# A change to a kernel

A Trainium2 kernel in raw Bass. Each change is traced through the code before it is run; then its result is given, and at the end why.

## The inputs

From the reference program:

~~~python
kernel_name = 'mk_adaln_d1_jaxref_r8_e04ca5'
~~~

The reference program's inputs, by name, type and shape:

~~~text
L0_attn_x: float32 [8, 256, 256]
L0_attn_qkv_w: float32 [768, 256]
L0_attn_proj_w: float32 [256, 256]
L0_attn_proj_b: float32 [256]
L0_ffn_gate_w: float32 [16, 256]
L0_ffn_w1: bfloat16 [16, 176, 256]
L0_ffn_w2: bfloat16 [16, 256, 176]
L0_ffn_w3: bfloat16 [16, 176, 256]
L0_ffn_sw1: bfloat16 [352, 256]
L0_ffn_sw2: bfloat16 [256, 352]
L0_ffn_sw3: bfloat16 [352, 256]
L0_c: float32 [8, 256]
L0_wmod: float32 [256, 1536]
~~~

## The kernel

This version passes the check below. Parts that the changes do not touch are left out, as marked.

~~~python
from contextlib import ExitStack
import concourse.bass as bass
import numpy as np
from concourse import mybir
F32 = mybir.dt.float32
I32 = mybir.dt.int32
BF16 = mybir.dt.bfloat16
ALU = mybir.AluOpType
ACT = mybir.ActivationFunctionType
AX = mybir.AxisListType
B, N, D = 8, 256, 256
T = B * N
P = 128
C = D // P
TT = T // P
U = N // P
HEADS, HD, WIN = 32, 8, 8
QB = 16
KB = 2 * QB
GH = 8
OC = GH * HD
G = D // OC
BL = P // QB
NBLK = G * GH
PADN = WIN + N + WIN
EPS = 1e-5
E, I, SI, TOPK = 16, 176, 352, 2
IH = I // 2
SK = -(-SI // P)
PARTS = 3
PB = 32 * PARTS
NS = (T * TOPK + E * (P - 1)) // P
RING = 4
GT = 4
GROUPS = TT // GT
STAGE = 2 * C * 6 * D
REST = C * E * SI - STAGE
ROUND = (0, TT - 3 * U, TT)
ROUNDS = len(ROUND) - 1
MOST = max(z - a for a, z in zip(ROUND, ROUND[1:]))
ZEROED = 6
AHEAD = 2
NONE = 8192
FC = {}
# ... lines 45 to 49 left out
FCW = _w
BCW = P + U * BL * QB + 2 * P
def build(nc, x, wqkvT, projT, proj_b, cT, wmod, gateT, w13T, w2T, sw13T, sw2T, cf, cb, out):
    ctx = ExitStack()
    with ctx:
        def sb(name, shape, dt=F32):
            return ctx.enter_context(nc.sbuf_tensor(name, shape, dt))
        def sem(name):
            return ctx.enter_context(nc.semaphore(name))
        class Region:
            def __init__(self, tensor):
                self.tensor, self.at = tensor, 0
            def take(self, pattern, shape, dt=F32):
                n = int(np.prod([v for v in shape])) * (2 if dt == BF16 else 4) // 4
                v = self.tensor[:, self.at:self.at + n]
                self.at += n
                assert self.at <= self.tensor.shape[1]
                if dt != F32:
                    v = v.bitcast(dt)
                if len(shape) == 1:
                    return v
                names = pattern.split()
                return v.rearrange(f"p ({pattern}) -> p {pattern}", **dict(zip(names[1:], shape[1:])))
# ... lines 73 to 78 left out
        last = Region(second_region)
# ... lines 80 to 83 left out
        xs = sb("xs", [P, TT, D])
# ... lines 85 to 98 left out
        gbb = sb("gbb", [P, B, D])
        bst2 = sb("bst2", [P, U, 6])
        mv2 = sb("mv2", [P, U, 2])
        ve2 = sb("ve2", [P, U])
        rstd2s = sb("rstd2s", [P, U])
        bst = sb("bst", [P, U, 6])
        mv = sb("mv", [P, U, 2])
        ve = sb("ve", [P, U])
        rstd = sb("rstd", [P, U])
        xn = attn.take("u d", (U, D,))
        hT = attn.take("c n", (C, N,))
        region = sb("region", [P, 12288])
        at = C * GH * N
        qbd = region[:, 0:at].rearrange("p (c h n) -> p c h n", c=C, h=GH)
        kT = attn.take("c n", (C, PADN,))
        qT = attn.take("c n", (C, N,))
        vS = attn.take("u d", (U, D,))
        S = region[:, at:at + 2048].rearrange("p (u g q) -> p u g q", u=U, g=GH)
        PT = region[:, at + 2048:at + 4096].rearrange("p (u g q) -> p u g q", u=U, g=GH)
# ... lines 118 to 124 left out
        OT = attn.take("u c t", (U, C, P,))
        ao = attn.take("u d", (U, D,))
        h2 = sb("h2", [P, U, D])
        hx = sb("hx", [P, TT, D])
        gws = sb("gws", [P, C, E])
# ... lines 130 to 167 left out
        nhalf = cft[:, FC["nhalf"][0]:FC["nhalf"][1]]
# ... lines 169 to 171 left out
        before = cbt[:, BCW - 2 * P:BCW - P]
        onesb = cbt[:, BCW - P:BCW]
        addmask = cbt[:, P:P + U * BL * QB].rearrange("p (u x q) -> p u x q", u=U, q=2 * QB)
        bank = [ctx.enter_context(nc.psum_tensor(f"bank{i}", [P, 1024], F32)) for i in range(4)]
        SP = [bank[0], bank[1]]
        SPV = [SP[u][:, :].rearrange("p (x h y t) -> p x h y t", x=BL // 2, h=GH, y=2) for u in range(U)]
        ZP = [bank[2][:, u * 512:u * 512 + D].rearrange("p (c t) -> p c t", c=C) for u in range(U)]
        SM = [bank[2][:, u * 512 + D:u * 512 + 2 * D].rearrange("p (c t) -> p c t", c=C) for u in range(U)]
        M0 = bank[3][:, 0:512]
        M1 = bank[3][:, 512:1024]
        M = [M0, M1]
        MB = [M[u][:, 0:C * P].rearrange("p (c t) -> p c t", c=C) for u in range(U)]
        LG = M1[:, C * P:C * P + U * E].rearrange("p (u e) -> p u e", u=U)
        def SA(n):
            return bank[n % 2][:, 0:GT * P]
        def SB(n):
            return bank[n % 2][:, 512:512 + GT * P]
        UPS = 3
        def UP(s):
            k = s % UPS
            return bank[k // 2][:, (k % 2) * 512:(k % 2) * 512 + 2 * I]
        RTP = bank[1][:, 512:512 + C * P]
        def HT(s):
            return bank[2][0:IH, (s % 2) * 512:(s % 2) * 512 + 2 * P].rearrange("p (k t) -> p k t", t=P)
        def YP(s):
            return bank[3][:, (s % 2) * 512:(s % 2) * 512 + D]
        ranks = M0[:, C * P:C * P + (MOST + 1) * E]
        sitting = bank[2][:, 512:512 + 2 * NS]
        vd = nc.dram_tensor("vd", [2, PADN, D], F32, kind="Internal").ap()
        moddram = nc.dram_tensor("moddram", [B, 6 * D], F32, kind="Internal").ap()
        hslots = nc.dram_tensor("hslots", [NS * P, D], F32, kind="Internal").ap()
        hslots_t = hslots.rearrange("(s p) d -> p s d", p=P)
        yrows = nc.dram_tensor("yrows", [TOPK * T, D], F32, kind="Internal").ap()
        l2_st, l2_mv, l2_ve, l2_rs, l2_xn, l2_mu, l2_h = (sem("l2_" + n) for n in (
            "st", "mv", "ve", "rs", "xn", "mu", "h"))
        xT_p, xT_s, lg_p, lg_s = (sem(n) for n in ("xT_p", "xT_s", "lg_p", "lg_s"))
        ld_g, ld_sw, ld_w2, ld_ew, w_s = (sem(n) for n in ("ld_g", "ld_sw", "ld_w2", "ld_ew", "w_s"))
        su_p, su_s, su_m, sy_p, sy_s, sh_s = (sem("s" + n) for n in ("u_p", "u_s", "u_m", "y_p", "y_s", "h_s"))
        rt, ohb_s, rank_p, rank_s, pos_s, gate_s, row_w = (sem(n) for n in (
            "rt", "ohb_s", "rank_p", "rank_s", "pos_s", "gate_s", "row_w"))
        row_z = sem("row_z")
        val_s, slot_p, who_s, exp_s = (sem(n) for n in ("val_s", "slot_p", "who_s", "exp_s"))
        up_p, silu_s, hid_s, ht_p, ht_s, y_p = (sem("m_" + n) for n in ("up", "silu", "hid", "ht", "hts", "y"))
        ld_pb = sem("ld_pb")
        rT_p, rT_s, yo_s = (sem(n) for n in ("rT_p", "rT_s", "yo_s"))
        fetch = [sem(f"fetch{k}") for k in range(RING)]
        put = [sem(f"put{k}") for k in range(RING)]
        ld_y = [sem(f"ld_y{k}") for k in range(B)]
        f_a, f_b, f_c, f_d = (sem("f_" + n) for n in "abcd")
        ld_c, ld_w = (sem("ld_" + n) for n in ("c", "w"))
        ld_x = [sem(f"ld_x{k}") for k in range(B)]
        ld_wm = [sem(f"ld_wm{k}") for k in range(3)]
        mod_c = sem("mod_c")
        c_exp, c_den, c_inv, c_silu = (sem("c_" + n) for n in ("exp", "den", "inv", "silu"))
        mod_p, mod_r, g_sgn, g_abs, g_fin, modT_p, modT_s, mod_st, mod_ld, ld_gb = (sem(n) for n in (
            "mod_p", "mod_r", "g_sgn", "g_abs", "g_fin", "modT_p", "modT_s", "mod_st", "mod_ld", "ld_gb"))
        pads, v_z, q_e, v_w, v_e, pb_s = (sem(n) for n in ("pads", "v_z", "q_e", "v_w", "v_e", "pb_s"))
        ln_st, ln_mv, ln_ve, ln_rs, ln_xn = (sem("ln_" + n) for n in ("st", "mv", "ve", "rs", "xn"))
        hT_p, hT_s, q_p, q_s, k_p, k_s, v_p, v_s = (sem(n) for n in (
            "hT_p", "hT_s", "q_p", "q_s", "k_p", "k_s", "v_p", "v_s"))
        s_p, s_m, s_t, s_mx, s_sub = (sem("s_" + n) for n in ("p", "m", "t", "mx", "sub"))
        pt_p, pt_s, z_p, z_r, o_s, pr_p, ga_s, x1_s = (sem(n) for n in (
            "pt_p", "pt_s", "z_p", "z_r", "o_s", "pr_p", "ga_s", "x1_s"))
        st_out = sem("st_out")
        block = ctx.enter_context(nc.Block())
        def wait(eng, s, v):
            if not (isinstance(v, int) and v <= 0):
                eng.wait_ge(s, v)
        def over(main):
            for it in range(B):
                main(it, it == 0, min(2, B - 1 - it))
        x_t = x.rearrange("(t p) d -> p t d", p=P)
        @block.sync
        def _(sp):
            sp.dma_start(cts[:, :, :], cT.rearrange("(c p) b -> p c b", p=P)).then_inc(ld_c, 16)
            wmod_t = wmod.rearrange("(c p) n -> p c n", p=P)
            def load_wmod(k):
                sp.dma_start(wms[:, :, k * 512:(k + 1) * 512], wmod_t[:, :, k * 512:(k + 1) * 512]).then_inc(ld_wm[k], 16)
            def load_x(b):
                sp.dma_start(xs[:, U * b:U * b + U, :], x_t[:, U * b:U * b + U, :]).then_inc(ld_x[b], 16)
            load_wmod(0)
            load_x(0)
# ... lines 254 to 260 left out
            def spread_q(b):
                wait(sp, q_s, b + 1)
                wait(sp, s_p, U * b)
                for h in range(GH):
                    sp.dma_start(qbd[h:P:GH, :, h, :], qT[h:P:GH, :, :]).then_inc(q_e, 16)
            def values_out(b):
                wait(sp, v_s, b + 1)
                wait(sp, v_e, 16 * G * (b - 1))
                sp.dma_start(vd[b % 2, WIN:WIN + N].rearrange("(u p) d -> p u d", p=P), vS[:, :, :]).then_inc(v_w, 16)
            def values_in(b):
                wait(sp, v_w, 16 * (b + 1))
                wait(sp, z_p, U * b)
                for o in range(G):
                    rows = vd[b % 2, :, OC * o:OC * (o + 1)]
                    sp.dma_start(vbd[KB * o:KB * (o + 1), :, o, :],
                                 bass.AP(rows.tensor, rows.offset, [[D, KB], [QB * D, N // QB], [1, OC]])).then_inc(v_e, 16)
            def modulation(b):
                wait(sp, l2_h, b - 1)
                wait(sp, mod_ld, 16 * b)
                sp.dma_start(modb[:, b % 2, :], moddram[b, 2 * D:5 * D].partition_broadcast(P)).then_inc(mod_ld, 16)
# ... lines 281 to 300 left out
            def load_rows(s):
                if s == 0:
                    sp.wait_ge(row_w, 16 * TOPK * TT)
                if s == 0:
                    sp.wait_ge(su_m, SK * AHEAD)
                wait(sp, rT_p, s - RING + 1)
                sp.dma_start(rows[:, s % RING, :], hslots[P * s:P * s + P]).then_inc(fetch[s % RING], 16)
# ... lines 308 to 317 left out
            for b in range(B):
                sp.wait_ge(f_d, b + 1)
                sp.dma_start(out_t[b], xs[:, U * b:U * b + U, :]).then_inc(st_out, 16)
            sp.wait_ge(st_out, 16 * B)
        @block.gpsimd
        def _(gp):
# ... lines 324 to 336 left out
            def load_shared():
                gp.dma_start(sw13[:, :, :], sw13T).then_inc(ld_sw, 16)
                gp.dma_start(sw2[:, :, :], sw2T).then_inc(ld_sw, 16)
            def load_second(k):
                for e in range(0, E, E // 2):
                    gp.dma_start(w2[:, k, e:e + E // 2, :], w2T[:, k, e:e + E // 2, :]).then_inc(ld_w2, 16)
            gp.wait_ge(ld_w, 64)
            def rstd1(b):
                wait(gp, ln_ve, b + 1)
                gp.tensor_tensor(rstd[:, :], ve[:, :], nhalf, ALU.pow).then_inc(ln_rs, 1)
            def rstd2(b):
                wait(gp, l2_ve, b + 1)
                gp.tensor_tensor(rstd2s[:, :], ve2[:, :], nhalf, ALU.pow).then_inc(l2_rs, 1)
            def modulated(b):
                wait(gp, l2_xn, b + 1)
                wait(gp, mod_ld, 16 * (b + 1))
                gp.tensor_tensor(h2[:, :, :], h2[:, :, :],
                                 modb[:, b % 2, 2 * D:3 * D].unsqueeze(1).to_broadcast([P, U, D]), ALU.mult).then_inc(l2_mu, 1)
                wait(gp, l2_mu, b + 1)
                gp.tensor_tensor(hx[:, U * b:U * b + U, :], h2[:, :, :],
                                 modb[:, b % 2, D:2 * D].unsqueeze(1).to_broadcast([P, U, D]), ALU.add).then_inc(l2_h, 1)
            def place_rows(r, i):
                if i == 0:
                    gp.wait_ge(pos_s, r + 1)
                k, t = divmod(i, ROUND[r + 1] - ROUND[r])
                t += ROUND[r]
                gp.indirect_dma_start(hslots, bass.IndirectOffsetOnAxis(ap=posi[:, 0, k * TT + t:k * TT + t + 1], axis=0),
                                      hx[:, t, :], None).then_inc(row_w, 16)
            def main(it, first, after):
                if not first:
                    rstd2(it - 1)
                if after > 1:
                    rstd1(it + 2)
                if not first:
                    modulated(it - 1)
                if it == 0:
# ... lines 373 to 379 left out
            FIRST = 4
# ... lines 381 to 388 left out
            def give(s):
                if s == 0:
                    gp.wait_ge(who_s, 2)
                wait(gp, yo_s, s + 1)
                gp.indirect_dma_start(yrows, bass.IndirectOffsetOnAxis(ap=sloti[:, s:s + 1], axis=0),
                                      yo[:, s % RING, :], None, bounds_check=TOPK * T - 1,
                                      oob_is_err=False).then_inc(put[s % RING], 16)
            for s in range(NS):
                give(s)
            for b in range(B):
                gp.wait_ge(f_b, b + 1)
                v = yk[:, 0, U * b:U * b + U, :]
                gp.tensor_tensor(v, v, gbb[:, b, :].unsqueeze(1).to_broadcast([P, U, D]),
                                 ALU.mult).then_inc(f_c, 1)
        @block.scalar
        def _(act):
            act.dma_start(cft[:, :], cf).then_inc(ld_w, 16)
            act.dma_start(wqkv[:, :, :], wqkvT.rearrange("(c p) n -> p c n", p=P)).then_inc(ld_w, 16)
            act.wait_ge(ld_c, 16)
            act.activation(csig[:, :, :], cts[:, :, :], ACT.Exp, scale=-1.0).then_inc(c_exp, 1)
            act.dma_start(cbt[:, :], cb).then_inc(ld_w, 16)
            act.dma_start(wpj[:, :, :], projT.rearrange("(c p) n -> p c n", p=P)).then_inc(ld_w, 16)
# ... lines 411 to 413 left out
            act.dma_start(gws[:, :, :], gateT.rearrange("(c p) e -> p c e", p=P)).then_inc(ld_g, 16)
            def scaled_h(b):
                wait(act, hT_p, b + 1)
                if b == 0:
                    act.wait_ge(modT_s, 1)
                for c in range(C):
                    last = act.activation(hT[:, c, :], M0[:, c * N:(c + 1) * N], ACT.Identity,
                                          scale=modT[:, 2 + c, b:b + 1], bias=modT[:, c, b:b + 1])
                last.then_inc(hT_s, 1)
            def keep_q(b):
                wait(act, q_p, b + 1)
                wait(act, q_e, 16 * GH * b)
                act.activation(qT[:, :, :].rearrange("p c n -> p (c n)"), M1, ACT.Copy).then_inc(q_s, 1)
            def keep_k(b):
                wait(act, k_p, b + 1)
                if b == 0:
                    act.wait_ge(pads, 2)
                wait(act, s_p, U * b)
                act.activation(kT[:, :, WIN:WIN + N], M0.rearrange("p (c n) -> p c n", c=C), ACT.Copy).then_inc(k_s, 1)
            def keep_v(b):
                wait(act, v_p, b + 1)
                wait(act, v_w, 16 * b)
                act.activation(vS[:, :, :].rearrange("p u d -> p (u d)"), M1, ACT.Copy).then_inc(v_s, 1)
            def turned_h(b):
                wait(act, xT_p, b + 1)
                if b == 0:
                    act.wait_ge(mod_st, 16)
                for u in range(U):
                    t = U * b + u
                    last = act.activation(xT[:, :, t * P:(t + 1) * P], MB[u], ACT.Copy)
                last.then_inc(xT_s, 1)
            def gate_exp(b):
                wait(act, lg_p, b + 1)
                act.activation(score[:, U * b:U * b + U, :], LG, ACT.Exp, scale=-1.0).then_inc(lg_s, 1)
            def exponent(it, u):
                n = U * it + u
                wait(act, pt_p, n + 1)
                wait(act, z_p, n - U + 1)
                act.activation(PT[:, u].rearrange("p h q -> p (h q)"), SP[u][:, :], ACT.Exp).then_inc(pt_s, 1)
            def main(it, first, after):
                if after:
                    scaled_h(it + 1)
                    keep_q(it + 1)
                exponent(it, 0)
                if after:
                    keep_k(it + 1)
                exponent(it, 1)
                if after:
                    keep_v(it + 1)
                if not first:
                    turned_h(it - 1)
                    gate_exp(it - 1)
                if it == 0:
                    act.wait_ge(pads, 7)
                if it < ZEROED:
                    a, z = it * NS // ZEROED, (it + 1) * NS // ZEROED
                    act.dma_start(hslots_t[:, a:z], zeros[:, :].unsqueeze(1).to_broadcast([P, z - a, D])).then_inc(row_z, 16)
                if it == 1:
                    act.wait_ge(mod_p, 3)
                    act.dma_start(staged[:, :], w13T[:, 0:STAGE]).then_inc(ld_ew, 16)
            scaled_h(0)
            keep_q(0)
            keep_k(0)
            keep_v(0)
            over(main)
            def silu_g(n):
                p = SI - (SK - 1) * P if n % SK == SK - 1 else P
                wait(act, su_p, n + 1)
                wait(act, su_m, n - 1)
                act.activation(act_g[0:p, n % 2, :], SA(n)[0:p], ACT.Silu).then_inc(su_s, 1)
            w13f = region[:, 0:C * E * SI]
            def widen(at, n, k, of):
                m = n // of
                act.activation(w13f[:, at + k * m:at + (k + 1) * m], staged[:, k * m:(k + 1) * m],
                               ACT.Copy).then_inc(w_s, 1)
            silu_g(0)
            turned_h(B - 1)
            silu_g(1)
            gate_exp(B - 1)
            silu_g(2)
            act.wait_ge(z_p, TT)
            act.wait_ge(ld_ew, 16)
            for n in range(3, SK * AHEAD):
                silu_g(n)
                widen(0, STAGE, n - 3, 3)
# ... lines 499 to 503 left out
            def silu(s):
                wait(act, up_p, s + 1)
                wait(act, hid_s, s - 1)
                act.activation(act_s[:, s % 2, :], UP(s)[:, 0:I], ACT.Silu).then_inc(silu_s, 1)
            def turned_hidden(s):
                wait(act, ht_p, s + 1)
                wait(act, y_p, s - 1)
                act.activation(hT2[0:IH, s % 2], HT(s), ACT.Copy).then_inc(ht_s, 1)
            def result(s):
                wait(act, y_p, s + 1)
                wait(act, put[s % RING], 16 * (s // RING))
                act.activation(yo[:, s % RING, :], YP(s), ACT.Copy).then_inc(yo_s, 1)
# ... lines 516 to 524 left out
            def scaled_y(b):
                act.wait_ge(ld_y[b], 16 * TOPK)
                if b == 0:
                    act.wait_ge(gate_s, 1)
                for u in range(U):
                    last = act.activation(yk[:, 0, U * b + u], yk[:, 0, U * b + u], ACT.Copy,
                                          scale=gatew[:, 0, U * b + u:U * b + u + 1])
                last.then_inc(f_a, 1)
            for n in range(SK * AHEAD, SK * GROUPS):
# ... lines 534 to 536 left out
            for b in range(SK * (GROUPS - AHEAD) - 2, B):
                scaled_y(b)
        @block.vector
        def _(dve):
            def stats(xt, k):
                for u in range(U):
                    last = dve.bn_stats(bst[:, u], xt(u))
                last.then_inc(ln_st, 1)
                wait(dve, ln_st, k)
                for u in range(U):
                    last = dve.bn_aggr(mv[:, u], bst[:, u])
                last.then_inc(ln_mv, 1)
                wait(dve, ln_mv, k)
                dve.tensor_scalar(ve[:, :], mv[:, :, 1], EPS, None, ALU.add).then_inc(ln_ve, 1)
            def ln1_stats(b):
                dve.wait_ge(ld_x[b], 16)
                stats(lambda u: xs[:, U * b + u, :], b + 1)
            def ln1_apply(b):
                wait(dve, ln_rs, b + 1)
                wait(dve, hT_p, b)
                for u in range(U):
                    last = dve.tensor_scalar(xn[:, u], xs[:, U * b + u, :], mv[:, u, 0:1], rstd[:, u:u + 1],
                                             ALU.subtract, ALU.mult)
                last.then_inc(ln_xn, 1)
            dve.wait_ge(c_exp, 1)
            dve.tensor_scalar(csig[:, :, :], csig[:, :, :], 1.0, None, ALU.add).then_inc(c_den, 1)
            dve.wait_ge(c_den, 1)
            dve.reciprocal(csig[:, :, :], csig[:, :, :]).then_inc(c_inv, 1)
            dve.wait_ge(c_inv, 1)
            dve.tensor_tensor(cts[:, :, :], cts[:, :, :], csig[:, :, :], ALU.mult).then_inc(c_silu, 1)
            dve.wait_ge(mod_p, 1)
            dve.tensor_copy(modrow[:, 0:D], bank[0][0:B, 0:D])
            dve.tensor_scalar(modrow[:, D:2 * D], bank[0][0:B, D:2 * D], 1.0, None, ALU.add).then_inc(mod_c, 1)
            ln1_stats(0)
            ln1_apply(0)
            dve.wait_ge(modT_p, 1)
            dve.tensor_copy(modT[:, :, :], M1[:, 0:4 * B]).then_inc(modT_s, 1)
            ln1_stats(1)
            ln1_apply(1)
            dve.wait_ge(mod_p, 3)
            dve.tensor_copy(modrow[:, 2 * D:4 * D], bank[0][0:B, 512:1024])
            dve.tensor_scalar(modrow[:, 4 * D:5 * D], bank[1][0:B, 0:D], 1.0, None, ALU.add)
            dve.tensor_copy(modrow[:, 5 * D:6 * D], bank[1][0:B, D:2 * D]).then_inc(mod_r, 1)
            dve.wait_ge(mod_r, 1)
            for i, k in enumerate((2, 5)):
                g = modrow[:, k * D:(k + 1) * D]
                dve.tensor_scalar(gtmp[:, i], g, 0.0, 2.0, ALU.is_ge, ALU.mult)
                last = dve.scalar_tensor_tensor(gtmp[:, 2 + i], g, -1.0, g, ALU.mult, ALU.max)
            last.then_inc(g_sgn, 1)
            dve.wait_ge(g_sgn, 1)
            dve.tensor_scalar(gtmp[:, 0:2], gtmp[:, 0:2], -1.0, None, ALU.add)
            dve.tensor_scalar(gtmp[:, 2:4], gtmp[:, 2:4], 0.25, None, ALU.max).then_inc(g_abs, 1)
            dve.wait_ge(g_abs, 1)
            for i, k in enumerate((2, 5)):
                last = dve.tensor_tensor(modrow[:, k * D:(k + 1) * D], gtmp[:, i], gtmp[:, 2 + i], ALU.mult)
            last.then_inc(g_fin, 1)
            def by_window(it, u):
                n = U * it + u
                wait(dve, s_p, n + 1)
                wait(dve, pt_p, n - U + 1)
                dve.tensor_tensor(S[:, u].rearrange("p g (m t) -> p (g m) t", t=QB),
                                  SP[u][:, :].rearrange("p (m t) -> p m t", t=QB),
                                  window.unsqueeze(1).to_broadcast([P, BL * GH, QB]), ALU.mult).then_inc(s_m, 1)
            def turn_s(it, u):
                n = U * it + u
                wait(dve, s_m, n + 1)
                wait(dve, z_p, n - U + 1)
                dve.transpose(PT[:, u].rearrange("p g q -> p (g q)"),
                              S[:, u].rearrange("p g q -> p (g q)")).then_inc(s_t, 1)
            def less_maximum(it, u):
                n = U * it + u
                wait(dve, s_t, n + 1)
                sv = PT[:, u].rearrange("p g (k j) -> p (g k) j", j=KB)
                dve.tensor_reduce(mx[:, u], sv, AX.X, ALU.max).then_inc(s_mx, 1)
                wait(dve, s_mx, n + 1)
                dve.tensor_tensor(S[:, u].rearrange("p g (k j) -> p (g k) j", j=KB), sv,
                                  mx[:, u, :].unsqueeze(2).to_broadcast([P, NBLK, KB]), ALU.subtract).then_inc(s_sub, 1)
            def over_sum(it, u):
                n = U * it + u
                wait(dve, z_p, n + 1)
                dve.reciprocal(rsum[:, u], SM[u]).then_inc(z_r, 1)
                wait(dve, z_r, n + 1)
                wait(dve, pr_p, n - U + 1)
                dve.tensor_tensor(OT[:, u], ZP[u], rsum[:, u], ALU.mult).then_inc(o_s, 1)
            def residual(it, u):
                n = U * it + u
                wait(dve, pr_p, n + 1)
                wait(dve, mod_ld, 16 * (it + 1))
                dve.tensor_tensor(ao[:, u], SP[u][:, 512:512 + D], modb[:, it % 2, 0:D], ALU.mult).then_inc(ga_s, 1)
                wait(dve, ga_s, n + 1)
                dve.tensor_tensor(xs[:, n, :], xs[:, n, :], ao[:, u], ALU.add).then_inc(x1_s, 1)
            def ln2_stats(it):
                wait(dve, x1_s, U * it + U)
                for u in range(U):
                    last = dve.bn_stats(bst2[:, u], xs[:, U * it + u, :])
                last.then_inc(l2_st, 1)
                wait(dve, l2_st, it + 1)
                for u in range(U):
                    last = dve.bn_aggr(mv2[:, u], bst2[:, u])
                last.then_inc(l2_mv, 1)
                wait(dve, l2_mv, it + 1)
                dve.tensor_scalar(ve2[:, :], mv2[:, :, 1], EPS, None, ALU.add).then_inc(l2_ve, 1)
            def ln2_apply(it):
                wait(dve, l2_rs, it + 1)
                wait(dve, l2_h, it)
                for u in range(U):
                    last = dve.tensor_scalar(h2[:, u], xs[:, U * it + u, :], mv2[:, u, 0:1], rstd2s[:, u:u + 1],
                                             ALU.subtract, ALU.mult)
                last.then_inc(l2_xn, 1)
            links = [0]
            def link(ins):
                links[0] += 1
                ins.then_inc(rt, 1)
                dve.wait_ge(rt, links[0])
            def chances(r):
                a, z = ROUND[r], ROUND[r + 1]
                dve.wait_ge(lg_s, z // U)
                link(dve.tensor_scalar(score[:, a:z], score[:, a:z], 1.0, None, ALU.add))
                link(dve.reciprocal(score[:, a:z], score[:, a:z]))
            def pick(k, r):
                a, z = ROUND[r], ROUND[r + 1]
                n = [P, z - a, E]
                left = cand[:, 0:z - a]
                revb = rev.unsqueeze(1).to_broadcast(n)
                link(dve.tensor_reduce(top[:, k, a:z], score[:, a:z], AX.X, ALU.max))
                link(dve.tensor_tensor(left, score[:, a:z], top[:, k, a:z].unsqueeze(2).to_broadcast(n), ALU.is_equal))
                link(dve.tensor_tensor(left, left, revb, ALU.mult))
                link(dve.tensor_reduce(rtop[:, k, a:z], left, AX.X, ALU.max))
                link(dve.tensor_tensor(oh[:, k, a:z], rtop[:, k, a:z].unsqueeze(2).to_broadcast(n), revb, ALU.is_equal))
                if k == 0:
                    link(dve.scalar_tensor_tensor(score[:, a:z], oh[:, 0, a:z], -2.0, score[:, a:z], ALU.mult, ALU.add))
            def chosen(r):
                a, z = ROUND[r], ROUND[r + 1]
                dve.tensor_tensor(ohb[:, a:z, :], oh[:, 0, a:z], oh[:, 1, a:z], ALU.add).then_inc(ohb_s, 1)
            def ranked(r):
                a, z = ROUND[r], ROUND[r + 1]
                n = z - a
                dve.wait_ge(rank_p, r + 1)
                link(dve.tensor_tensor(score[:, a:z], ranks[:, 0:n * E].rearrange("p (t e) -> p t e", e=E),
                                       have[:, :].unsqueeze(1).to_broadcast([P, n, E]), ALU.add))
                dve.tensor_tensor(have[:, :], have[:, :], ranks[:, n * E:(n + 1) * E], ALU.add).then_inc(rank_s, 1)
                dve.wait_ge(rank_s, r + 1)
            new, shift, diff, keep, last_shift = (apart[:, q] for q in range(5))
            def new_tiles(r):
                link(dve.tensor_scalar(cnti[:, :], have[:, :], float(P - 1), None, ALU.add))
                link(dve.tensor_scalar(cnti[:, :], cnti[:, :], P.bit_length() - 1, None, ALU.arith_shift_right))
                link(dve.tensor_copy(tiles_of[:, r + 1], cnti[:, :]))
                link(dve.tensor_tensor(new, tiles_of[:, r + 1], tiles_of[:, r], ALU.subtract))
                link(dve.tensor_tensor_scan(behind[:, r + 1], one, new, behind[:, r, E - 1:E], ALU.mult, ALU.add))
                link(dve.tensor_tensor(shift, behind[:, r + 1], tiles_of[:, r + 1], ALU.subtract))
                link(dve.tensor_tensor(diff, last_shift, shift, ALU.subtract))
            def placed(r):
                a, z = ROUND[r], ROUND[r + 1]
                n = [P, z - a, E]
                rank, near = score[:, a:z], cand[:, 0:z - a]
                link(dve.scalar_tensor_tensor(near, rank, 1.0 / P,
                                              tiles_of[:, r].unsqueeze(1).to_broadcast(n), ALU.mult, ALU.is_lt))
                link(dve.tensor_tensor(near, near, diff.unsqueeze(1).to_broadcast(n), ALU.mult))
                link(dve.tensor_tensor(near, near, shift.unsqueeze(1).to_broadcast(n), ALU.add))
                link(dve.scalar_tensor_tensor(near, near, float(P), rank, ALU.mult, ALU.add))
                link(dve.tensor_tensor(oh[:, :, a:z], oh[:, :, a:z],
                                       near.unsqueeze(1).to_broadcast([P, TOPK, z - a, E]), ALU.mult))
                pos_r = pos[:, :].rearrange("p (k t) -> p k t", k=TOPK)[:, :, a:z]
                link(dve.tensor_reduce(pos_r, oh[:, :, a:z], AX.X, ALU.add))
                dve.tensor_copy(posi[:, 0].rearrange("p (k t) -> p k t", k=TOPK)[:, :, a:z], pos_r).then_inc(pos_s, 1)
                link(dve.scalar_tensor_tensor(keep, new, 0.0, diff, ALU.is_gt, ALU.mult))
                link(dve.tensor_tensor(last_shift, last_shift, keep, ALU.subtract))
            def main(it, first, after):
                if after == 0:
                    ranked(0)
                less_maximum(it, 0)
                by_window(it, 1)
                turn_s(it, 1)
                less_maximum(it, 1)
                if after == 1:
                    chances(0)
                elif after == 0:
                    new_tiles(0)
                over_sum(it, 0)
                if not first:
                    ln2_stats(it - 1)
                if after > 1:
                    ln1_stats(it + 2)
                elif after == 1:
                    pick(0, 0)
                if not first:
                    ln2_apply(it - 1)
                residual(it, 0)
                if after > 1:
                    ln1_apply(it + 2)
                elif after == 1:
                    pick(1, 0)
                    chosen(0)
                else:
                    placed(0)
                over_sum(it, 1)
                if after:
                    by_window(it + 1, 0)
                    turn_s(it + 1, 0)
                residual(it, 1)
            def modulated(b):
                dve.wait_ge(l2_xn, b + 1)
                dve.wait_ge(mod_ld, 16 * (b + 1))
                dve.tensor_tensor(h2[:, :, :], h2[:, :, :],
                                  modb[:, b % 2, 2 * D:3 * D].unsqueeze(1).to_broadcast([P, U, D]), ALU.mult).then_inc(l2_mu, 1)
                dve.wait_ge(l2_mu, b + 1)
                dve.tensor_tensor(hx[:, U * b:U * b + U, :], h2[:, :, :],
                                  modb[:, b % 2, D:2 * D].unsqueeze(1).to_broadcast([P, U, D]), ALU.add).then_inc(l2_h, 1)
            dve.wait_ge(ld_pb, 16 * PARTS)
            dve.tensor_copy(pb3[:, :], pb[:, :]).then_inc(pb_s, 1)
            for k in range(1, PARTS):
                dve.wait_ge(pb_s, 2 * k - 1)
                for q in range(k, PARTS):
                    a = slice(32 * q, 32 * q + 32)
                    last = dve.tensor_tensor(pb[a, :], pb[a, :], pb3[a, :], ALU.subtract)
                last.then_inc(pb_s, 1)
                dve.wait_ge(pb_s, 2 * k)
                for q in range(k, PARTS):
                    a = slice(32 * q, 32 * q + 32)
                    last = dve.tensor_copy(pb3[a, :], pb[a, :])
                last.then_inc(pb_s, 1)
            by_window(0, 0)
            turn_s(0, 0)
            over(main)
            ln2_stats(B - 1)
            ln2_apply(B - 1)
            modulated(B - 1)
            TK = TOPK * TT
            def gates():
                link(dve.tensor_tensor(den[:, :], top[:, 0], top[:, 1], ALU.add))
                link(dve.reciprocal(den[:, :], den[:, :]))
                dve.tensor_tensor(gatew[:, :, :], top[:, :, :], den[:, :].unsqueeze(1).to_broadcast([P, TOPK, TT]),
                                  ALU.mult).then_inc(gate_s, 1)
            def owners(r):
                link(dve.tensor_tensor(owner[:, :, :], tileno.unsqueeze(2).to_broadcast([P, NS, E]),
                                       behind[:, r + 1].unsqueeze(1).to_broadcast([P, NS, E]), ALU.is_ge))
                link(dve.tensor_reduce(slot[:, 2 + r], owner[:, :, :], AX.X, ALU.add))
            def owned():
                link(dve.tensor_tensor(slot[:, 2], slot[:, 2], slot[:, 3], ALU.add))
                link(dve.tensor_copy(expert[:, 1:NS + 1], slot[:, 2]))
                dve.tensor_scalar(expert[:, 1:NS + 1], expert[:, 1:NS + 1], E - 1, None, ALU.bitwise_and).then_inc(exp_s, 1)
            def lanes():
                dve.wait_ge(pos_s, ROUNDS)
                link(dve.tensor_scalar(posi[:, 1], posi[:, 0], P - 1, None, ALU.bitwise_and))
                link(dve.tensor_scalar(posi[:, 2], posi[:, 0], P.bit_length() - 1, None, ALU.arith_shift_right))
                link(dve.tensor_copy(posf[:, :, :], posi[:, 1:3]))
            def lane_onehot(k):
                wait(dve, su_p, SK * AHEAD)
                dve.tensor_tensor(lane_oh[k], lane.unsqueeze(1).to_broadcast([P, TT, P]),
                                  posf[:, 0, k * TT:(k + 1) * TT].unsqueeze(2).to_broadcast([P, TT, P]), ALU.is_equal)
            def tile_onehot():
                link(dve.tensor_tensor(tile_oh[:, :, :], tileno.unsqueeze(1).to_broadcast([P, TK, NS]),
                                       posf[:, 1].unsqueeze(2).to_broadcast([P, TK, NS]), ALU.is_equal))
                dve.tensor_tensor(val[:, :, 0], tile_oh[:, :, :], turn.unsqueeze(2).to_broadcast([P, TK, NS]), ALU.mult)
                dve.tensor_scalar(val[:, :, 1], tile_oh[:, :, :], row1, None, ALU.mult).then_inc(val_s, 1)
            def who():
                dve.wait_ge(slot_p, 1)
                dve.wait_ge(exp_s, 1)
                dve.tensor_copy(slot[:, 0:2], sitting.rearrange("p (k s) -> p k s", k=2)).then_inc(who_s, 1)
                dve.wait_ge(who_s, 1)
                link(dve.scalar_tensor_tensor(slot[:, 2], slot[:, 0], float(P), slot[:, 1], ALU.mult, ALU.add))
                link(dve.tensor_scalar(slot[:, 3], slot[:, 1], 0.0, float(NONE), ALU.is_equal, ALU.mult))
                dve.scalar_tensor_tensor(sloti[:, :], slot[:, 2], -1.0, slot[:, 3], ALU.add, ALU.add).then_inc(who_s, 1)
            def times_b(n):
                p = SI - (SK - 1) * P if n % SK == SK - 1 else P
                g, f = divmod(n, SK)
                wait(dve, su_s, n + 1)
                wait(dve, sy_p, GT * (g - 1))
                dve.tensor_tensor(hid_g[0:p, g % 2, f, :], act_g[0:p, n % 2, :], SB(n)[0:p], ALU.mult).then_inc(su_m, 1)
            def base(t):
                wait(dve, sy_p, t + 1)
                dve.tensor_tensor(yg[:, t % 2, :], YP(t), gbb[:, t // U, :], ALU.mult).then_inc(sy_s, 1)
                wait(dve, sy_s, t + 1)
                dve.tensor_tensor(xs[:, t, :], xs[:, t, :], yg[:, t % 2, :], ALU.add).then_inc(sh_s, 1)
            def bases(g):
                for t in range(GT * g, GT * g + GT):
                    base(t)
# ... lines 814 to 838 left out
            def rows_turned(s):
                wait(dve, rT_p, s + 1)
                wait(dve, up_p, s - 1)
                dve.tensor_copy(rT[:, s % 2].rearrange("p c t -> p (c t)"), RTP).then_inc(rT_s, 1)
            def hidden(s):
                wait(dve, silu_s, s + 1)
                wait(dve, ht_p, s - 1)
                dve.tensor_tensor(hid[:, s % 2, :], act_s[:, s % 2, :], UP(s)[:, I:2 * I], ALU.mult).then_inc(hid_s, 1)
            def finish(b):
                dve.wait_ge(f_c, b + 1)
                dve.wait_ge(sh_s, U * b + U)
                v = xs[:, U * b:U * b + U, :]
                dve.tensor_tensor(v, v, yk[:, 0, U * b:U * b + U, :], ALU.add).then_inc(f_d, 1)
# ... lines 852 to 860 left out
            def combine(b):
                dve.wait_ge(f_a, b + 1)
                for u in range(U):
                    k = U * b + u
                    last = dve.scalar_tensor_tensor(yk[:, 0, k], yk[:, 1, k], gatew[:, 1, k:k + 1], yk[:, 0, k],
                                                    ALU.mult, ALU.add)
                last.then_inc(f_b, 1)
# ... lines 868 to 900 left out
        def _(pe):
            pe.wait_ge(c_silu, 1)
            def modulate(j):
                pe.wait_ge(ld_wm[j], 16)
                o = bank[j // 2][0:B, (j % 2) * 512:(j % 2 + 1) * 512]
                for c in range(C):
                    last = pe.matmul(o, cts[:, c, :], wms[:, c, j * 512:(j + 1) * 512], start=c == 0, stop=c == C - 1)
                last.then_inc(mod_p, 1)
# ... lines 909 to 914 left out
            def turn_x(b):
                wait(pe, ln_xn, b + 1)
                wait(pe, k_s, b)
                wait(pe, xT_s, b - 2)
                for c in range(C):
                    for u in range(U):
                        last = pe.transpose(M0[:, c * N + u * P:c * N + (u + 1) * P],
                                            xn[:, u, c * P:(c + 1) * P], ident)
                last.then_inc(hT_p, 1)
            def product(o, off, done):
                for c in range(C):
                    for k in range(C):
                        last = pe.matmul(o[:, c * N:(c + 1) * N], wqkv[:, k, off + c * P:off + (c + 1) * P],
                                         hT[:, k, :], start=k == 0, stop=k == C - 1)
                last.then_inc(done, 1)
            def make_q(b):
                wait(pe, hT_s, b + 1)
                wait(pe, v_s, b)
                wait(pe, lg_s, b - 2)
                product(M1, 0, q_p)
            def make_k(b):
                product(M0, D, k_p)
            def make_v(b):
                wait(pe, q_s, b + 1)
                for u in range(U):
                    for k in range(C):
                        last = pe.matmul(M1[:, u * D:(u + 1) * D], hT[:, k, u * P:(u + 1) * P],
                                         wqkv[:, k, 2 * D:3 * D], start=k == 0, stop=k == C - 1)
                last.then_inc(v_p, 1)
# ... lines 944 to 964 left out
            def turn_p(it, u):
                wait(pe, s_sub, U * it + u + 1)
                for h in range(GH):
                    last = pe.transpose(SP[u][:, h * P:(h + 1) * P], S[:, u, h, :], ident)
                last.then_inc(pt_p, 1)
# ... lines 970 to 987 left out
            def project(it, u):
                n = U * it + u
                wait(pe, o_s, n + 1)
                if n == 0:
                    pe.wait_ge(pb_s, 2 * PARTS - 1)
                o = SP[u][:, 512:512 + D]
                pe.matmul(o, ones_row[:, :], pb3[:, :], start=True, stop=False)
                for c in range(C):
                    last = pe.matmul(o, OT[:, u, c, :], wpj[:, c, :], start=False, stop=c == C - 1)
                last.then_inc(pr_p, 1)
            def turn_h(b):
                wait(pe, l2_h, b + 1)
                wait(pe, k_s, min(b + 3, B))
                wait(pe, v_s, min(b + 3, B))
                wait(pe, xT_s, b)
                wait(pe, lg_s, b)
                wait(pe, rank_s, b - B + 3 if b < B - 1 else 0)
                for u in range(U):
                    for c in range(C):
                        last = pe.transpose(MB[u][:, c, :], hx[:, U * b + u, c * P:(c + 1) * P], ident)
                last.then_inc(xT_p, 1)
            def gate(b):
                wait(pe, xT_s, b + 1)
                if b == 0:
                    pe.wait_ge(ld_g, 16)
                for u in range(U):
                    t = U * b + u
                    for c in range(C):
                        last = pe.matmul(LG[:, u], xT[:, c, t * P:(t + 1) * P], gws[:, c, :], start=c == 0, stop=c == C - 1)
                last.then_inc(lg_p, 1)
            def count(r):
                pe.wait_ge(ohb_s, r + 1)
                pe.wait_ge(k_s, B)
                a, z = ROUND[r], ROUND[r + 1]
                n = z - a
                pe.matmul(ranks[:, 0:n * E], before, ohb[:, a:z, :].rearrange("p t e -> p (t e)"),
                          start=True, stop=False, skip_group_check=True)
                for t in range(n):
                    last = pe.matmul(ranks[:, (t + 1) * E:(n + 1) * E].rearrange("p (t e) -> p t e", e=E), onesb,
                                     ohb[:, a + t, :].unsqueeze(1).to_broadcast([P, n - t, E]), start=False,
                                     stop=t == n - 1, skip_group_check=True)
                last.then_inc(rank_p, 1)
            def main(it, first, after):
                if after:
                    turn_x(it + 1)
# ... lines 1033 to 1062 left out
            def up_shared(n):
                g, f = divmod(n, SK)
                p = SI - (SK - 1) * P if f == SK - 1 else P
                wait(pe, su_m, n - 1)
                for half, o in enumerate((SA(n), SB(n))):
                    for c in range(C):
                        last = pe.matmul(o[0:p], sw13[:, c, half * SI + f * P:half * SI + f * P + p],
                                         xT[:, c, g * GT * P:(g + 1) * GT * P], start=c == 0, stop=c == C - 1)
                last.then_inc(su_p, 1)
            def down_shared(g):
                wait(pe, su_m, SK * (g + 1))
                for i in range(GT):
                    wait(pe, sy_s, GT * g + i - 1)
                    for f in range(SK):
                        p = SI - (SK - 1) * P if f == SK - 1 else P
                        last = pe.matmul(YP(i), hid_g[0:p, g % 2, f, i * P:(i + 1) * P], sw2[0:p, f, :],
                                         start=f == 0, stop=f == SK - 1)
                    last.then_inc(sy_p, 1)
            def sitters():
                pe.wait_ge(val_s, 1)
                for k in range(TOPK * TT):
                    last = pe.matmul(sitting, lane_oh[k // TT][:, k % TT, :], val[:, k].rearrange("p v s -> p (v s)"),
                                     start=k == 0, stop=k == TOPK * TT - 1)
                last.then_inc(slot_p, 1)
# ... lines 1087 to 1102 left out
            def turn_rows(s):
                wait(pe, fetch[s % RING], 16 * (s // RING + 1))
                wait(pe, rT_s, s)
                for c in range(C):
                    last = pe.transpose(RTP[:, c * P:(c + 1) * P], rows[:, s % RING, c * P:(c + 1) * P], ident)
                last.then_inc(rT_p, 1)
# ... lines 1109 to 1111 left out
            def load_experts(i):
                regs = (held, later)[i % 2][:NS - RING * i]
                pe.reg_load(regs, expert[0:1, 1 + RING * i:1 + RING * i + len(regs)])
                experts[RING * i:RING * i + len(regs)] = [pe.snap(r, min_val=0, max_val=E - 1) for r in regs]
            def up(s):
                wait(pe, rT_s, s + 1)
                wait(pe, hid_s, s - UPS + 1)
                for c in range(C):
                    last = pe.matmul(UP(s), rT[:, s % 2, c, :], w13[:, c, bass.ds(experts[s], 1), :],
                                     start=c == 0, stop=c == C - 1)
                last.then_inc(up_p, 1)
            def turn_hidden(s):
                wait(pe, hid_s, s + 1)
                wait(pe, ht_s, s - 1)
                for k in range(2):
                    last = pe.transpose(HT(s)[:, k, :], hid[:, s % 2, k * IH:(k + 1) * IH], ident)
                last.then_inc(ht_p, 1)
            def down(s):
                wait(pe, ht_s, s + 1)
                wait(pe, yo_s, s - 1)
                for k in range(2):
                    last = pe.matmul(YP(s), hT2[0:IH, s % 2, k, :], w2[:, k, bass.ds(experts[s], 1), :],
                                     start=k == 0, stop=k == 1)
                last.then_inc(y_p, 1)
# ... lines 1136 to 1162 left out
_OUT = (B, N, D)
def kernel(**inputs):
# ... lines 1165 to 1176 left out
    cf[:, slice(*FC["window"])] = np.tile(m, (G, 1))
# ... lines 1178 to 1191 left out
    cb[:, P:P + U * BL * QB] = np.tile(np.where(ok, 0.0, -1e30).reshape(KB, -1), (G, 1))
# ... lines 1193 to 1222 left out
    args = {k: nc.dram_tensor(k, v.shape, mybir.dt.from_np(v.dtype), kind="ExternalInput").ap()
            for k, v in arrays.items()}
    out = nc.dram_tensor("out", (T, D), F32, kind="ExternalOutput").ap()
# ... lines 1226 to 1229 left out
~~~

## The check

Each version is built for the chip and then run in the instruction-level simulator with its race detector on. The run must end, and the outputs must be finite and agree with the reference within bounds. A version can fail by a data race, a semaphore race, a deadlock, NaN or inf, wrong values, a read of memory that it has not written, or a refusal by the build. The simulator fills memory that was never written with NaN and refuses most reads of bytes that still belong to an earlier tile.

## Change 1, to the kernel above

~~~diff
--- before.py
+++ after.py
@@ -105,6 +105,10 @@
         mv = sb("mv", [P, U, 2])
         ve = sb("ve", [P, U])
         rstd = sb("rstd", [P, U])
+        less1 = sb("less1", [P, U])
+        less2 = sb("less2", [P, U])
+        off1 = sb("off1", [P, U])
+        off2 = sb("off2", [P, U])
         xn = attn.take("u d", (U, D,))
         hT = attn.take("c n", (C, N,))
         region = sb("region", [P, 12288])
@@ -210,6 +214,7 @@
         rt, ohb_s, rank_p, rank_s, pos_s, gate_s, row_w = (sem(n) for n in (
             "rt", "ohb_s", "rank_p", "rank_s", "pos_s", "gate_s", "row_w"))
         row_z = sem("row_z")
+        ln_pw, l2_pw = sem("ln_pw"), sem("l2_pw")
         val_s, slot_p, who_s, exp_s = (sem(n) for n in ("val_s", "slot_p", "who_s", "exp_s"))
         up_p, silu_s, hid_s, ht_p, ht_s, y_p = (sem("m_" + n) for n in ("up", "silu", "hid", "ht", "hts", "y"))
         ld_pb = sem("ld_pb")
@@ -343,10 +348,16 @@
             gp.wait_ge(ld_w, 64)
             def rstd1(b):
                 wait(gp, ln_ve, b + 1)
-                gp.tensor_tensor(rstd[:, :], ve[:, :], nhalf, ALU.pow).then_inc(ln_rs, 1)
+                wait(gp, ln_xn, b - 1)
+                gp.tensor_tensor(rstd[:, :], ve[:, :], nhalf, ALU.pow).then_inc(ln_pw, 1)
+                gp.wait_ge(ln_pw, b + 1)
+                gp.tensor_tensor(off1[:, :], less1[:, :], rstd[:, :], ALU.mult).then_inc(ln_rs, 1)
             def rstd2(b):
                 wait(gp, l2_ve, b + 1)
-                gp.tensor_tensor(rstd2s[:, :], ve2[:, :], nhalf, ALU.pow).then_inc(l2_rs, 1)
+                wait(gp, l2_xn, b)
+                gp.tensor_tensor(rstd2s[:, :], ve2[:, :], nhalf, ALU.pow).then_inc(l2_pw, 1)
+                gp.wait_ge(l2_pw, b + 1)
+                gp.tensor_tensor(off2[:, :], less2[:, :], rstd2s[:, :], ALU.mult).then_inc(l2_rs, 1)
             def modulated(b):
                 wait(gp, l2_xn, b + 1)
                 wait(gp, mod_ld, 16 * (b + 1))
@@ -420,6 +431,20 @@
                     last = act.activation(hT[:, c, :], M0[:, c * N:(c + 1) * N], ACT.Identity,
                                           scale=modT[:, 2 + c, b:b + 1], bias=modT[:, c, b:b + 1])
                 last.then_inc(hT_s, 1)
+            def ln1_apply(b):
+                wait(act, ln_rs, b + 1)
+                wait(act, hT_p, b)
+                for u in range(U):
+                    last = act.activation(xn[:, u], xs[:, U * b + u, :], ACT.Identity,
+                                          scale=rstd[:, u:u + 1], bias=off1[:, u:u + 1])
+                last.then_inc(ln_xn, 1)
+            def ln2_apply(b):
+                wait(act, l2_rs, b + 1)
+                wait(act, l2_h, b)
+                for u in range(U):
+                    last = act.activation(h2[:, u], xs[:, U * b + u, :], ACT.Identity,
+                                          scale=rstd2s[:, u:u + 1], bias=off2[:, u:u + 1])
+                last.then_inc(l2_xn, 1)
             def keep_q(b):
                 wait(act, q_p, b + 1)
                 wait(act, q_e, 16 * GH * b)
@@ -461,6 +486,10 @@
                 if after:
                     keep_v(it + 1)
                 if not first:
+                    ln2_apply(it - 1)
+                if after > 1:
+                    ln1_apply(it + 2)
+                if not first:
                     turned_h(it - 1)
                     gate_exp(it - 1)
                 if it == 0:
@@ -471,7 +500,9 @@
                 if it == 1:
                     act.wait_ge(mod_p, 3)
                     act.dma_start(staged[:, :], w13T[:, 0:STAGE]).then_inc(ld_ew, 16)
+            ln1_apply(0)
             scaled_h(0)
+            ln1_apply(1)
             keep_q(0)
             keep_k(0)
             keep_v(0)
@@ -486,6 +517,7 @@
                 m = n // of
                 act.activation(w13f[:, at + k * m:at + (k + 1) * m], staged[:, k * m:(k + 1) * m],
                                ACT.Copy).then_inc(w_s, 1)
+            ln2_apply(B - 1)
             silu_g(0)
             turned_h(B - 1)
             silu_g(1)
@@ -543,21 +575,16 @@
                     last = dve.bn_stats(bst[:, u], xt(u))
                 last.then_inc(ln_st, 1)
                 wait(dve, ln_st, k)
+                wait(dve, ln_rs, k - 1)
                 for u in range(U):
                     last = dve.bn_aggr(mv[:, u], bst[:, u])
                 last.then_inc(ln_mv, 1)
                 wait(dve, ln_mv, k)
+                dve.tensor_scalar(less1[:, :], mv[:, :, 0], -1.0, None, ALU.mult)
                 dve.tensor_scalar(ve[:, :], mv[:, :, 1], EPS, None, ALU.add).then_inc(ln_ve, 1)
             def ln1_stats(b):
                 dve.wait_ge(ld_x[b], 16)
                 stats(lambda u: xs[:, U * b + u, :], b + 1)
-            def ln1_apply(b):
-                wait(dve, ln_rs, b + 1)
-                wait(dve, hT_p, b)
-                for u in range(U):
-                    last = dve.tensor_scalar(xn[:, u], xs[:, U * b + u, :], mv[:, u, 0:1], rstd[:, u:u + 1],
-                                             ALU.subtract, ALU.mult)
-                last.then_inc(ln_xn, 1)
             dve.wait_ge(c_exp, 1)
             dve.tensor_scalar(csig[:, :, :], csig[:, :, :], 1.0, None, ALU.add).then_inc(c_den, 1)
             dve.wait_ge(c_den, 1)
@@ -568,11 +595,9 @@
             dve.tensor_copy(modrow[:, 0:D], bank[0][0:B, 0:D])
             dve.tensor_scalar(modrow[:, D:2 * D], bank[0][0:B, D:2 * D], 1.0, None, ALU.add).then_inc(mod_c, 1)
             ln1_stats(0)
-            ln1_apply(0)
             dve.wait_ge(modT_p, 1)
             dve.tensor_copy(modT[:, :, :], M1[:, 0:4 * B]).then_inc(modT_s, 1)
             ln1_stats(1)
-            ln1_apply(1)
             dve.wait_ge(mod_p, 3)
             dve.tensor_copy(modrow[:, 2 * D:4 * D], bank[0][0:B, 512:1024])
             dve.tensor_scalar(modrow[:, 4 * D:5 * D], bank[1][0:B, 0:D], 1.0, None, ALU.add)
@@ -631,18 +656,13 @@
                     last = dve.bn_stats(bst2[:, u], xs[:, U * it + u, :])
                 last.then_inc(l2_st, 1)
                 wait(dve, l2_st, it + 1)
+                wait(dve, l2_rs, it)
                 for u in range(U):
                     last = dve.bn_aggr(mv2[:, u], bst2[:, u])
                 last.then_inc(l2_mv, 1)
                 wait(dve, l2_mv, it + 1)
+                dve.tensor_scalar(less2[:, :], mv2[:, :, 0], -1.0, None, ALU.mult)
                 dve.tensor_scalar(ve2[:, :], mv2[:, :, 1], EPS, None, ALU.add).then_inc(l2_ve, 1)
-            def ln2_apply(it):
-                wait(dve, l2_rs, it + 1)
-                wait(dve, l2_h, it)
-                for u in range(U):
-                    last = dve.tensor_scalar(h2[:, u], xs[:, U * it + u, :], mv2[:, u, 0:1], rstd2s[:, u:u + 1],
-                                             ALU.subtract, ALU.mult)
-                last.then_inc(l2_xn, 1)
             links = [0]
             def link(ins):
                 links[0] += 1
@@ -719,15 +739,11 @@
                     ln1_stats(it + 2)
                 elif after == 1:
                     pick(0, 0)
-                if not first:
-                    ln2_apply(it - 1)
                 residual(it, 0)
-                if after > 1:
-                    ln1_apply(it + 2)
-                elif after == 1:
+                if after == 1:
                     pick(1, 0)
                     chosen(0)
-                else:
+                elif after == 0:
                     placed(0)
                 over_sum(it, 1)
                 if after:
@@ -759,7 +775,6 @@
             turn_s(0, 0)
             over(main)
             ln2_stats(B - 1)
-            ln2_apply(B - 1)
             modulated(B - 1)
             TK = TOPK * TT
             def gates():
~~~

### Trace

1. Hunks in order.
- New SBUF [P,U] buffers `less1`, `less2`, `off1`, `off2`, and semaphores `ln_pw`, `l2_pw`.
- GpSimd `rstd1`/`rstd2`: new waits `wait(gp, ln_xn, b - 1)` and `wait(gp, l2_xn, b)`. The pow now increments `ln_pw`/`l2_pw`. A multiply into `off1`/`off2` increments `ln_rs`/`l2_rs`.
- Scalar gains `ln1_apply` (writes `xn`) and `ln2_apply` (writes `h2`), called in `main`, before `scaled_h(0)` and `keep_q(0)`, and before `silu_g(0)`.
- Vector gains waits on `ln_rs` and `l2_rs` before `bn_aggr`, plus writes of `less1`/`less2`. It loses both applies with their waits. `else` becomes `elif after == 0`.

2. Operands. `activation(..., Identity, scale=rstd[:, u:u+1], bias=off1[:, u:u+1])` computes rstd*x - mean*rstd, which equals (x-mean)*rstd. Both scalars are [P,1] fp32, the form `scaled_h` uses. The GpSimd multiply touches SBUF only. The buffers add a few tens of bytes per partition. Values and legality close.

3. Are `less1` and `mv` ordered? Vector writes `less1`, then `ve` with `ln_ve`. The Trainium skill's PSUM page calls the Vector queue strict FIFO, so the increment on the later instruction covers the earlier one. GpSimd waits `ln_ve >= b+1`. The next write of `less1` for k=b+2 follows `wait(dve, ln_rs, k-1)`, meaning the multiply of b has ended. `mv` is overwritten after that same wait. `less2` mirrors this with `wait(dve, l2_rs, it)`.

4. Does the multiply read a finished `rstd`? The pow increments `ln_pw`, and `gp.wait_ge(ln_pw, b + 1)` stands between. The GPSIMD page asks for such a wait when other cores' partitions are read. It closes, as does `l2_pw`.

5. Second norm, write after read. `rstd2(b)` overwrites `rstd2s` and `off2` after `l2_xn >= b`, i.e. after apply b-1 finished. b=0: no prior reader. b=1: needs 1. b=7: needs 7. The threshold is exact.

6. First norm, write after read. `rstd1(b)` overwrites `rstd` and `off1`, which `ln1_apply(b-1)` reads. That apply raises `ln_xn` to b, yet the wait asks for b-1. b=1 asks for 0, and `wait` emits nothing; b=2 asks for 1 where 2 is needed. Does another chain supply the order?

7. Steady state, b=it+2. The reader is `ln1_apply(it+1)`. `ln_ve` for b comes from Vector's `ln1_stats(it+2)`, after `over_sum(it,0)`, which waits `z_p >= 2*it+1`. That product consumes `PT` after `exponent(it,0)`; its exact wait line is left out. Scalar issues this exponent after `scaled_h(it+1)`, which waits `hT_p >= it+2`, and `turn_x(it+1)` waits `ln_xn >= it+2`. For it=0, b=2: `ln_xn >= 2` is implied. For it=3, b=5: `ln_xn >= 5`. The last is b=7, it=5: 7. These trips close, apart from that unseen PE line.

8. Startup, b=1. Vector runs `ln1_stats(0)`, `dve.wait_ge(modT_p, 1)`, the `modT` copy, then `ln1_stats(1)`, which waits `ln_rs >= 1` and raises `ln_ve` to 2. Scalar's `ln1_apply(0)` also starts at `ln_rs >= 1`. None of Vector's printed waits observes `ln_xn` or `hT_p`. Formerly `ln1_apply(0)` sat on Vector before `ln1_stats(1)`, so `ln_ve = 2` covered the read of `rstd`. Now GpSimd may enter pow(1) while Scalar still reads `rstd[:, u:u+1]` of b=0. A remaining possible cover is `modT_p`: if PE turned `modT` after `turn_x(0)`, it would imply `ln_xn >= 1`. The PE lines between `modulate` and `turn_x` and the prologue calls are left out, as is the place of `rstd1(1)`. By data, the modulation transposes need `modrow`, not `xn`, so nothing printed supplies the order.

9. Data of Scalar's new reads. `xs` is loaded under `ld_x[b]`, seen by Vector and passed on through `ln_ve`, `ln_rs`. In `ln2_apply`, `xs` comes from `residual`, through `x1_s`, `l2_ve`, `l2_rs`. `residual(b)` overwrites `xs` after `pr_p`, whose chain passes through `hT_p`, hence after `ln1_apply(b)`. `base(t)` overwrites `xs` after Vector's `modulated(B-1)` waited `l2_xn >= 8`. All close.

10. `xn` and `h2`. Scalar rewrites `xn` after `hT_p >= b`, so PE has read the old one. `h2` is rewritten after `l2_h >= b`. PE and GpSimd wait `ln_xn` and `l2_xn`. These close.

11. Deadlock. Scalar `main(3)`: `ln2_apply(2)` needs `l2_rs=3`, from `rstd2(2)`, from Vector `ln2_stats(2)` after `over_sum(3,0)`. That needs `exponent(3,0)`, already issued. `rstd2(2)` needs `l2_xn=2`, given in `main(2)`. `ln1_apply(5)` needs `rstd1(5)` and `hT_p=5`, which `turn_x(4)` gives at the start of PE `main(3)`. At it=0 only `ln1_apply(2)` runs. At it=6 and 7 only `ln2_apply` runs. After the loop `ln2_apply(7)` precedes `silu_g(0)`, while Vector's `ln2_stats(7)` needs only residuals. No cycle is visible.

12. Branches. `after` takes 2, 1, 0, so `elif after == 0: placed(0)` keeps `placed` in the last trip only. The removed Vector wait on `hT_p` guarded only `xn`; the wait on `l2_h` guarded `h2`. `modb` remains protected through `l2_h`, since GpSimd's `modulated` follows `ln2_stats` and both residuals.

13. Weighing. Every second-norm edge is exact; the first-norm guard is one short. Steady trips are covered by the attention chain. At b=1 the overwrite of `rstd`/`off1` against `ln1_apply(0)` has no printed ordering, with the unseen PE prologue as a possible cover. The forecast is a data race there, with a pass if `turn_x(0)` precedes the transposes behind `modT_p`.

Verdict before the run: it fails with a data race (chance of passing: 36 in 100).

### Result

The version failed with a data race.

~~~text
RaceCondition: Single-core race (core 0)
WRITE(rstd) without proper synchronization with prior op READ(rstd) which is Activation instruction #10, but this WRITE is only synchronized with Activation instructions through #3.
Prior Instruction I-825 : ACT Activation wait:S[ln_rs]>=1 out=[dt.float32@second_region_set+2048:[[7680, 128], [1, 256]]] in=[dt.float32@xs_set:[[4096, 128], [1, 256]], dt.float32@off1_set:[[2, 128], [1, 1]], dt.float32@rstd_set:[[2, 128], [1, 1]], 0] func=ActivationFunctionType.Identity 
Current Instruction I-394 :  PL TensorTensor wait:S[ln_ve]>=2 out=[dt.float32@rstd_set:[[2, 128], [1, 2]]] in=[dt.float32@ve_set:[[2, 128], [1, 2]], dt.float32@cft_set+176:[[418, 128], [1, 2]]] op=AluOpType.pow  update:S[ln_pw]++1
~~~

## Trying a fix

Steps 6 and 8 found it: the message's WRITE(rstd), waiting `ln_ve>=2`, is the pow of `rstd1(1)`; its READ(rstd), waiting `ln_rs>=1`, belongs to Scalar's `ln1_apply(0)`. `wait(gp, ln_xn, b - 1)` emits nothing there. `rstd1(b)` needs `ln_xn >= b`, as `rstd2` has for `l2_xn`.

~~~diff
--- before.py
+++ after.py
@@ -349,5 +349,5 @@
             def rstd1(b):
                 wait(gp, ln_ve, b + 1)
-                wait(gp, ln_xn, b - 1)
+                wait(gp, ln_xn, b)
                 gp.tensor_tensor(rstd[:, :], ve[:, :], nhalf, ALU.pow).then_inc(ln_pw, 1)
                 gp.wait_ge(ln_pw, b + 1)
~~~

At b=1 GpSimd now waits for `ln1_apply(0)`, so both `rstd` and `off1` are rewritten after their readers, and the same holds at every later b. `ln1_apply(b-1)` does not depend on `rstd1(b)`, so the wait itself closes no cycle. No buffer or semaphore is added. The remaining risk is the moved applies: Scalar now holds `turned_h(it-1)` behind them, and the PE order in `main` is left out, so a hidden deadlock or race may still show. A pass is likelier. Chance of passing: 83 in 100.

The patched version passed the check.

The run confirms the repaired threshold and shows that the moved applies bring no deadlock or further race in this check; the patched version was not run on a chip. The patch cures the fault. It gives up only the overlap of `rstd1(b)`, and of the GpSimd work queued behind it, with `ln1_apply(b-1)`. For the writes of `rstd` and `off1` that overlap was the race itself. Both applies stay on Scalar. The matching guard in `rstd2` is already exact, so no other place needs mending.

## Why change 1 failed

The deciding rule is in the Trainium skill's overview: engines run in parallel unless a semaphore orders them, and unsynced access to the same memory is a real hazard. Before the change the apply stood on Vector between `ln1_stats(0)` and `ln1_stats(1)`, so the count that released the next pow came behind the read. On a chip, batch 0 could be scaled by batch 1's values; how often is not known.

The trace in hindsight. The forecast was right. Steps 6 and 8 decided it.

Step 11 is false in "`ln2_stats(7)` needs only residuals". It also has `wait(dve, l2_rs, it)`, here 7. That comes from `rstd2(6)`, which needs `l2_xn` 6, given by `ln2_apply(5)` in Scalar `main(6)`, so there is still no cycle.

Step 3 rests on "strict FIFO", which states queue order and not completion; neither run settles that on a chip.

Steps 7 and 8 named left-out PE lines. The message settles step 8's doubt: nothing through `modT_p` orders the read. Step 7 stays untested: the patched version waits for `ln_xn` >= b on every trip, so it does not rely on that chain, and the failing run reported only the b=1 pair.

To carry over. When a reader moves from the engine that also produced the next input to another engine, look for what still orders the overwrite after the read. Where no other chain does, set the guard from the count that the last reader raises. Test the first reuse too, where a threshold of 0 emits no wait at all.
